# A change to a kernel

A Trainium2 kernel in raw Bass. Each change is traced through the code before it is run; then its result is given, and at the end why.

## The inputs

From the reference program:

~~~python
kernel_name = 'mk_sandwich_d1_jaxref_r8_28b76e'
_drawn_inputs = setup_inputs
def setup_inputs(seed: int=0):
    np.random.seed(seed)
    _w = jnp.asarray
    def _L0_attn_setup():
        import jax, jax.numpy as jnp
        import numpy as np
        N_HEAD = 32
        ROPE_BASE = 10000.0
        def _rope_cos_sin(T, n_elem, dtype):
            theta = 1.0 / ROPE_BASE ** (jnp.arange(0, n_elem, 2, dtype=dtype) / n_elem)
            seq_idx = jnp.arange(T, dtype=dtype)
            idx_theta = jnp.outer(seq_idx, theta)
            idx_theta2 = jnp.concatenate([idx_theta, idx_theta], axis=-1)
            return (jnp.cos(idx_theta2), jnp.sin(idx_theta2))
        def _apply_rope(x, cos, sin):
            d2 = x.shape[-1] // 2
            rot = jnp.concatenate([-x[..., d2:], x[..., :d2]], axis=-1)
            return x * cos + rot * sin
        key = jax.random.key(seed)
        k1, k2, k3, k4 = jax.random.split(key, 4)
        B, T, C = (1, 256, 512)
        s_in = 1.0 / np.sqrt(C)
        return {'x': jax.random.normal(k1, (B, T, C), jnp.float32), 'w_attn': jax.random.normal(k2, (3 * C, C), jnp.float32) * s_in, 'w_proj': jax.random.normal(k3, (C, C), jnp.float32) * s_in, 'adapter_wte': jax.random.normal(k4, (10, C), jnp.float32), 'gating': jnp.ones((1,), jnp.float32)}
    _L0_attn_in = _L0_attn_setup()
    def _L0_ffn_setup():
        import jax, jax.numpy as jnp
        import numpy as np
        D = 512
        F = 1376
        B, S = (4, 256)
        key = jax.random.key(seed)
        k_x, k_g, k_u, k_d = jax.random.split(key, 4)
        scale = 0.02
        return {'x': jax.random.normal(k_x, (B, S, D), dtype=jnp.float32), 'W_gate': jax.random.normal(k_g, (F, D), dtype=jnp.float32) * scale, 'W_up': jax.random.normal(k_u, (F, D), dtype=jnp.float32) * scale, 'W_down': jax.random.normal(k_d, (D, F), dtype=jnp.float32) * scale}
    _L0_ffn_in = _L0_ffn_setup()
    _d = {'L0_attn_x': _L0_attn_in['x'], 'L0_attn_w_attn': _L0_attn_in['w_attn'], 'L0_attn_w_proj': _L0_attn_in['w_proj'], 'L0_attn_adapter_wte': _L0_attn_in['adapter_wte'], 'L0_attn_gating': _L0_attn_in['gating'], 'L0_ffn_W_gate': _L0_ffn_in['W_gate'], 'L0_ffn_W_up': _L0_ffn_in['W_up'], 'L0_ffn_W_down': _L0_ffn_in['W_down']}
    _x0 = _d['L0_attn_x']
    _d['L0_attn_x'] = jax.random.normal(jax.random.fold_in(jax.random.key(seed), 1), (2, 1024, 512), dtype=_x0.dtype)
    del _x0
    return _d
def setup_inputs(seed=0):
    import zlib
    import numpy as np
    out = dict(_drawn_inputs(seed))
    spreads = {}
    factors = {}
    for name, (base, spread) in spreads.items():
        noise = np.random.default_rng([zlib.crc32(name.encode()), seed]).standard_normal(out[name].shape)
        drawn = base * np.exp(spread * noise) if base else spread * noise
        out[name] = jnp.asarray(drawn.astype(out[name].dtype))
    for name, factor in factors.items():
        out[name] = (out[name] * factor).astype(out[name].dtype)
    return out
~~~

## The kernel

This version passes the check below. Parts that the changes do not touch are left out, as marked.

~~~python
import concourse.bass as bass
from concourse import mybir
from concourse.alu_op_type import AluOpType as ALU
from contextlib import ExitStack
F32 = mybir.dt.float32
F32R = mybir.dt.float32r
BF16 = mybir.dt.bfloat16
ACT = mybir.ActivationFunctionType
AX = mybir.AxisListType
P = 128
B, T, C = 2, 1024, 512
H, D = 32, 16
HALF = D // 2
F = 1376
AT = 10
BLK = 512
NB = B * T // BLK
HB = T // BLK
TT = BLK // P
NT = B * T // P
CC = C // P
HG = 4
NHG = H // HG
NG = B * NHG
KT = T // P
KQ = 4 * D
KR = 96
VW = D + 1
HT = P // HALF
# ... lines 30 to 37 left out
NBUF = 3
# ... lines 39 to 47 left out
def wait_alone(engine, passed, sem, value):
    engine.wait_ge(sem, value)
    engine.sem_inc(passed, 1)
def split_matmuls(nc, out, pairs):
    last = None
    for k, (lh, ll, rh, rl) in enumerate(pairs):
        nc.tensor.matmul(out, lh, rh, start=k == 0, stop=False)
        nc.tensor.matmul(out, lh, rl, start=False, stop=False)
        last = nc.tensor.matmul(out, ll, rh, start=False, stop=k == len(pairs) - 1)
    return last
def over(ap, times, axis):
    shape = list(ap.shape)
    shape.insert(axis, times)
    return ap.unsqueeze(axis).to_broadcast(shape)
def stage_inputs(nc, semctx, passed, d, ident, minus_half):
# ... lines 63 to 70 left out
    with ExitStack() as ctx:
        def sb(name, shape, dt=F32):
            return ctx.enter_context(nc.sbuf_tensor(name, shape, dt))
# ... lines 74 to 93 left out
        xT_h, xT_l = sb("xT_h", [P, CC, BLK], F32R), sb("xT_l", [P, CC, BLK], F32R)
        qr = sb("qr", [P, 4, BLK])
        kr = sb("kr", [P, 2, 2, BLK])
        part_h, part_l = sb("part_h", [P, 2, 2, BLK], F32R), sb("part_l", [P, 2, 2, BLK], F32R)
# ... lines 98 to 104 left out
        ps_qk = ctx.enter_context(nc.psum_tensor("ps_qk", [P, 4, BLK], F32))
        ps_t = ctx.enter_context(nc.psum_tensor("ps_t", [P, 2, BLK], F32))
        ps_v = ctx.enter_context(nc.psum_tensor("ps_v", [P, C], F32))
        ps_a = ctx.enter_context(nc.psum_tensor("ps_a", [P, BLK], F32))
        block = ctx.enter_context(nc.Block())
        @block.sync
        def _(sp):
# ... lines 112 to 120 left out
            with sp.Fori(0, B) as b:
                for half in range(HB):
                    n = b * HB + half
                    for pair in range(4):
                        s, g = pair % 2, pair % 2
                        to = d["q_parts"] if pair < 2 else d["k_parts"]
                        use = n * 2 + pair // 2 + 1
                        for part, src, made in ((0, part_h, high), (1, part_l, low)):
                            sp.wait_ge(made[s], use)
                            for hf in range(2):
                                sp.dma_start(to[part, bass.ds(b * H + g * HT, HT), HALF * hf:HALF * (hf + 1),
                                                half * BLK:(half + 1) * BLK],
# ... lines 133 to 149 left out
        def _(pool):
# ... lines 151 to 168 left out
            with pool.Fori(0, B) as b:
                for half in range(HB):
                    n = b * HB + half
                    for pair in range(4):
                        s, use = pair % 2, n * 2 + pair // 2
                        r = qr[:, 2 * pair:2 * pair + 2] if pair < 2 else kr[:, s]
# ... lines 175 to 177 left out
                        if pair < 2:
                            pool.wait_ge(as_ps, TT * n)
                        pool.tensor_tensor(r[:, 0], rope_t[:, s, 0], rope_t[:, s, 1], op=ALU.subtract)
# ... lines 181 to 184 left out
                        pool.tensor_tensor(part_l[:, s], r, part_h[:, s].bitcast(F32), op=ALU.subtract)\
                            .then_inc(low[s], 1)
                    rstd_of(n + 1)
                    for tt in range(TT):
# ... lines 189 to 191 left out
                        pool.tensor_tensor(a_prob[:, tt % 2].rearrange("p (h a) -> p h a", a=AT), a_p[:, tt % 2],
                                           over(a_gain[:, tt % 2], AT, 2), op=ALU.mult).then_inc(as_prob, 1)
        @block.scalar
        def _(act):
# ... lines 196 to 207 left out
            with act.Fori(0, B) as b:
                for half in range(HB):
                    n = b * HB + half
# ... lines 211 to 213 left out
                    def high_of(pair):
                        s, use = pair % 2, n * 2 + pair // 2
# ... lines 216 to 218 left out
                        act.activation(part_h[:, s], qr[:, 2 * pair:2 * pair + 2] if pair < 2 else kr[:, s],
# ... lines 220 to 241 left out
                    for step in (high_of, 0), (high_of, 1), (high_of, 2), (exp_of, 0), (high_of, 3), (exp_of, 1), \
                            (v_of, 0), (pT_of, 0), (exp_of, 2), (v_of, 1), (ya_of, 0), (pT_of, 1), (exp_of, 3), \
                            (v_of, 2), (ya_of, 1), (pT_of, 2), (v_of, 3), (ya_of, 2), (pT_of, 3), (ya_of, 3):
                        step[0](step[1])
        @block.vector
        def _(dve):
            def stats_of(n, at):
# ... lines 249 to 251 left out
                wait_alone(dve, passed, stat_step, 2 * TT * n + TT)
# ... lines 253 to 257 left out
            def normalize(n, at):
                dve.wait_ge(x_rstd, n + 1)
                dve.wait_ge(xT_ps, CC * n)
                for tt in range(TT):
                    last = nc.vector.tensor_scalar(xn[:, tt], x[:, at, tt], meanvar[:, tt, 0:1], rstd[:, tt:tt + 1],
                                                   ALU.subtract, ALU.mult)
                last.then_inc(xn_ready, 1)
# ... lines 265 to 267 left out
            for k in range(8):
                dve.wait_ge(w_high, k + 1)
                cols = slice(k * P, (k + 1) * P)
                nc.vector.tensor_tensor(wqk_l[:, :, cols], wqk_raw[:, :, cols], wqk_h[:, :, cols].bitcast(F32),
                                        op=ALU.subtract).then_inc(w_low, 1)
            dve.wait_ge(w_high, 9)
            nc.vector.tensor_tensor(a_l[:], a_raw[:], a_h[:].bitcast(F32), op=ALU.subtract).then_inc(w_low, 1)
            dve.wait_ge(w_high, 10)
            nc.vector.tensor_tensor(wv_l[:], wv_raw[:], wv_h[:].bitcast(F32), op=ALU.subtract).then_inc(w_low, 1)
            dve.wait_ge(masks, 2)
            dve.wait_ge(ad_ps, 1)
            for t in range(4):
                last = nc.vector.tensor_tensor(ak[:, t], over(ps_a[:, 16 * t:16 * t + AT], HT, 1), head_of[:],
                                               op=ALU.mult)
            last.then_inc(ad_ready, 1)
            dve.wait_ge(ad_ps, 2)
            nc.vector.tensor_tensor(av[:], ps_v[0:A8, :].rearrange("p (g n) -> p g n", g=4),
                                    over(head_row[:].rearrange("p h w -> p (h w)"), 4, 1),
                                    op=ALU.mult).then_inc(ad_ready, 1)
            dve.wait_ge(x_in[1], 16 * (NB - 1))
            with dve.Fori(0, B) as b:
                for half in range(HB):
                    n = b * HB + half
                    for c in range(CC):
                        dve.wait_ge(xT_high, n * CC + c + 1)
                        nc.vector.tensor_tensor(xT_l[:, c], ps_t[:, c % 2], xT_h[:, c].bitcast(F32),
                                                op=ALU.subtract).then_inc(xT_low, 1)
                    def rope(pair):
                        s, use = pair % 2, n * 2 + pair // 2
                        cols = slice(half * BLK, (half + 1) * BLK)
                        dve.wait_ge(qk_ps[s], use + 1)
                        dve.wait_ge(rot[s], use)
                        if pair < 2:
                            dve.wait_ge(w_low, 8)
                        for k, (half_tile, table) in enumerate(((0, cos), (1, sin), (1, cos), (0, sin))):
                            last = nc.vector.tensor_tensor(rope_t[:, s, k], ps_qk[:, 2 * s + half_tile],
                                                           table[:, cols], op=ALU.mult)
                        last.then_inc(roped[s], 1)
                    def center(tt):
# ... lines 307 to 309 left out
                        nc.vector.tensor_reduce(a_max[:], scores, axis=AX.X, op=ALU.max).then_inc(as_step, 1)
                        dve.wait_ge(as_step, 3 * m + 1)
                        dve.wait_ge(as_prob, n * TT + max(tt - 1, 0))
                        nc.vector.tensor_tensor(a_p[:, tt % 2], scores, over(a_max[:], AT, 2), op=ALU.subtract)\
                            .then_inc(as_sub, 1)
                    def gain(tt):
                        m = n * TT + tt
                        dve.wait_ge(as_exp, m + 1)
                        nc.vector.tensor_reduce(a_sum[:], a_p[:, tt % 2], axis=AX.X, op=ALU.add)\
# ... lines 319 to 322 left out
                        nc.vector.tensor_scalar(a_gain[:, tt % 2], a_rcp[:], gate[:, 0:1], None, ALU.mult)\
# ... lines 324 to 331 left out
                    after = b * HB + 1 if half == 0 else (1 - b) * HB
# ... lines 333 to 340 left out
        def _(pe):
            pe.wait_ge(w_low, 9)
            for t in range(4):
                cols = slice(C + t * P, C + (t + 1) * P)
                last = split_matmuls(nc, ps_a[:, 16 * t:16 * t + AT],
                                     [(wqk_h[:, c, cols], wqk_l[:, c, cols], a_h[:, c], a_l[:, c])
                                      for c in range(CC)])
            last.then_inc(ad_ps, 1)
            pe.wait_ge(w_low, 10)
            pe.wait_ge(a8_ready, 2)
            split_matmuls(nc, ps_v[0:A8, :],
                          [(a8_h[:, c].rearrange("p h a -> p (h a)"), a8_l[:, c].rearrange("p h a -> p (h a)"),
                            wv_h[:, c], wv_l[:, c]) for c in range(CC)]).then_inc(ad_ps, 1)
            pe.wait_ge(ad_ready, 2)
            with pe.Fori(0, B) as b:
                for half in range(HB):
                    n = b * HB + half
                    pe.wait_ge(xn_ready, n + 1)
                    for c in range(CC):
                        if c == 0:
                            pe.wait_ge(aT_ready, TT * n)
                        elif c == 1:
                            pe.wait_ge(ya_ready[1], 2 * n)
                        else:
                            pe.wait_ge(xT_low, CC * n + c - 1)
                        for tt in range(TT):
                            last = nc.tensor.transpose(ps_t[:, c % 2, tt * P:(tt + 1) * P],
                                                       xn[:, tt, c * P:(c + 1) * P], ident[:])
                        last.then_inc(xT_ps, 1)
                    def qk(pair):
                        s, use = pair % 2, n * 2 + pair // 2
                        pe.wait_ge(roped[s], use)
                        for hf in range(2):
                            for c in range(CC):
                                if pair == 0 and hf == 0:
                                    pe.wait_ge(xT_low, CC * n + c + 1)
                                cols = slice((2 * pair + hf) * P, (2 * pair + hf + 1) * P)
                                for k, (w, xt) in enumerate(((wqk_h, xT_h), (wqk_h, xT_l), (wqk_l, xT_h))):
                                    last = nc.tensor.matmul(ps_qk[:, 2 * s + hf], w[:, c, cols], xt[:, c],
                                                            start=c == k == 0, stop=c == CC - 1 and k == 2)
                        last.then_inc(qk_ps[s], 1)
                    def values(tt):
                        if tt == 0:
                            pe.wait_ge(v_ready[1], 2 * n)
                        else:
                            pe.wait_ge(v_ready[(tt - 1) % 2], 2 * n + (tt - 1) // 2 + 1)
                        rows = slice(tt * P, (tt + 1) * P)
                        split_matmuls(nc, ps_v[:], [(xT_h[:, c, rows], xT_l[:, c, rows], wv_h[:, c], wv_l[:, c])
                                                    for c in range(CC)]).then_inc(v_ps, 1)
                    def a_scores(tt):
                        if tt == 0:
                            pe.wait_ge(rot[0], 2 * n + 1)
                            pe.wait_ge(rot[1], 2 * n + 1)
                        pe.wait_ge(as_sub, n * TT + tt)
                        rows = slice(tt * P, (tt + 1) * P)
                        for g in range(2):
                            for hf in range(2):
                                last = nc.tensor.matmul(ps_a[:, g * HT * AT:(g + 1) * HT * AT],
                                                        qr[:, 2 * g + hf, rows],
                                                        ak[:, 2 * g + hf].rearrange("p h a -> p (h a)"),
                                                        start=hf == 0, stop=hf == 1)
                        last.then_inc(as_ps, 1)
                    def a_transpose(tt):
                        pe.wait_ge(as_prob, n * TT + tt + 1)
                        if tt == 0:
                            pe.wait_ge(xT_low, CC * n + 3)
                        else:
                            pe.wait_ge(aT_ready, n * TT + tt)
                        for g in range(4):
                            last = nc.tensor.transpose(ps_t[0:A8, 0, g * P:(g + 1) * P],
                                                       a_prob[:, tt % 2, g * A8:(g + 1) * A8], ident[:])
                        last.then_inc(aT_ps, 1)
                    def a_values(tt):
                        pe.wait_ge(aT_ready, n * TT + tt + 1)
                        if tt == 0:
                            pe.wait_ge(xT_low, CC * n + 4)
                        else:
                            pe.wait_ge(ya_ready[(tt - 1) % 2], 2 * n + (tt - 1) // 2 + 1)
                        for g in range(4):
                            last = nc.tensor.matmul(ps_t[:, 1, g * P:(g + 1) * P], a_pT[:, tt % 2, g], av[:, g],
                                                    start=True, stop=True)
                        last.then_inc(ya_ps, 1)
                    for step in (qk, 0), (qk, 1), (qk, 2), (a_scores, 0), (qk, 3), (a_scores, 1), (values, 0), \
                            (a_transpose, 0), (a_scores, 2), (values, 1), (a_values, 0), (a_transpose, 1), \
                            (a_scores, 3), (values, 2), (a_values, 1), (a_transpose, 2), (values, 3), \
# ... lines 426 to 437 stand in the diff
        q_op = [sb(f"q_op{i}", [KR, HG, T], F32R) for i in range(NBUF)]
        k_op = [sb(f"k_op{i}", [KR, HG, T], F32R) for i in range(NBUF)]
        vg = [sb(f"vg{i}", [P, KT, HG * VW]) for i in range(NBUF)]
        zeros = sb("zeros", [2, HG * T])
        prob = sb("prob", [P, 3, HG, BLK])
        mx = sb("mx", [P, HG * KT])
        neg = sb("neg", [P, 2, HG * KT], F32R)
        neg_T = sb("neg_T", [P, NBUF, 2, HG * KT])
        y_sb = sb("y_sb", [P, 2, BLK])
        ps_m = ctx.enter_context(nc.psum_tensor("ps_m", [P, 2, T], F32))
        ps_s = ctx.enter_context(nc.psum_tensor("ps_s", [P, 3, BLK], F32))
# ... lines 449 to 467 stand in the diff
                sp.wait_ge(m_ready[buf], use + 1)
                for part in range(2):
                    row = q_op[buf][KQ + part:KQ + part + 1].rearrange("r h (i b q) -> r (h i) b q", b=4, q=32)
                    for quarter in range(4):
# ... lines 472 to 513 stand in the diff
                    y = HG * u + HG - 1
                    wait_alone(pool, passed, s_exp[y % 3], (HG * NU // 3) * n + y // 3 + 1)
# ... lines 516 to 528 stand in the diff
                        y = HG * u + h
                        cols = slice(max(j - TT * c, 0) * P, BLK)
                        act.wait_ge(s_ps[y % 3], (HG * NU // 3) * n + y // 3 + 1)
                        act.activation(prob[:, u % 3, h, cols], ps_s[:, y % 3, cols], ACT.Exp, scale=D ** -0.5)\
                            .then_inc(s_exp[y % 3], 1)
# ... lines 534 to 577 stand in the diff
                for lo in range(0, end, BLK):
                    hi = min(lo + BLK, max(end, lo + 2 * P))
                    nc.tensor.matmul(ps_m[:, a % 2, lo:hi], q, k_op[buf][:, h, lo:hi], start=True,
                                     stop=end > lo + BLK)
                nc.tensor.matmul(ps_m[:, a % 2, end - P:end], ident_b[:], causal[:], start=False, stop=True)\
                    .then_inc(a_ps[a % 2], 1)
            def score(n, buf, u, h):
                c, j = units[u]
                y = HG * u + h
                pe.wait_ge(s_exp[y % 3], (HG * NU // 3) * n + y // 3)
                lo = min(max(j - TT * c, 0), 2) * P
                nc.tensor.matmul(ps_s[:, y % 3, lo:BLK], k_op[buf][:, h, j * P:(j + 1) * P],
                                 q_op[buf][:, h, c * BLK + lo:(c + 1) * BLK], start=True, stop=True)\
                    .then_inc(s_ps[y % 3], 1)
            def product(n, buf, u):
                c, j = units[u]
                y = HG * u + HG - 1
                pe.wait_ge(s_exp[y % 3], (HG * NU // 3) * n + y // 3 + 1)
                if j >= TT * c:
                    done = sum(jj >= TT * cc for cc, jj in units[:u + 1])
                    pe.wait_ge(masked, HB * TT * n + done)
                if j == 0 and c == 0:
                    pe.wait_ge(y_ready[1], n)
                elif j == 0:
                    pe.wait_ge(y_ready[0], n + 1)
                cols = slice(max(j - TT * c, 0) * P, BLK)
                for h in range(HG):
# ... lines 605 to 628 stand in the diff
        raw_in*2 f_high f_low*2 wp_in wp_high wp_low y_in*2 yad_in*2 xr_in*2 y_ps*2 y_rcp y_norm*2 y_sum*2
        yT_ps*2 yT_high*2 yT_low*2 o_ps*2 o_step o_var o_rstd z_ready*2 x1_ready*2 x1_out*2""")
    with ExitStack() as ctx:
        def sb(name, shape, dt=F32):
            return ctx.enter_context(nc.sbuf_tensor(name, shape, dt))
        w_h, w_l = w_all
        wp_raw = sb("wp_raw", [P, CC, C])
        wp_h, wp_l = sb("wp_h", [P, CC, C], F32R), sb("wp_l", [P, CC, C], F32R)
        raw = sb("raw", [P, 2, W_PIECE])
        y_t = sb("y_t", [P, 2, NHG, P])
        ya = sb("ya_sb", [P, 2, C])
        xr = sb("xr", [P, 2, C])
        rcp = sb("rcp", [P, 2, H])
        y_n = sb("y_n", [P, 2, C])
        yT_h, yT_l = sb("yT_h", [P, 2, CC, P], F32R), sb("yT_l", [P, 2, CC, P], F32R)
        st, mv = sb("p_st", [P, 6]), sb("p_mv", [P, 2, 2])
        ve, rs = sb("p_ve", [P, 2]), sb("p_rs", [P, 2])
        z = sb("z", [P, 2, C])
        ps_y = ctx.enter_context(nc.psum_tensor("ps_yt", [P, 2, 2 * BLK], F32))
        ps_t = ctx.enter_context(nc.psum_tensor("ps_yT", [P, 2, BLK], F32))
        ps_o = ctx.enter_context(nc.psum_tensor("ps_o", [P, 2, BLK], F32))
        block = ctx.enter_context(nc.Block())
        def pipeline(engine, first, second, third):
            first(0, 0, 0)
            first(1, 1, 0)
            second(0, 0, 0)
            with engine.Fori(0, (NT - 2) // 2) as t:
                for k in range(2):
                    first(2 * t + k + 2, k, t + 1)
                    second(2 * t + k + 1, 1 - k, t + k)
                    third(2 * t + k, k, t)
            second(NT - 1, 1, NT // 2 - 1)
            third(NT - 2, 0, NT // 2 - 1)
            third(NT - 1, 1, NT // 2 - 1)
        def nothing(m, s, use):
            pass
        @block.sync
        def _(sp):
            sp.dma_start(wp_raw[:], d["wp"]).then_inc(wp_in, 16)
            with sp.Fori(0, B) as b:
                with sp.Fori(0, KT // 2) as t:
                    for s in range(2):
                        use = b * (KT // 2) + t
                        m = b * KT + t * 2 + s
                        sp.wait_ge(y_ps[s], use)
                        sp.dma_start(y_t[:, s], d["y_groups"][bass.ds(b * NHG, NHG), :, bass.ds(t * (2 * P) + s * P, P)]
                                     .rearrange("g p q -> p g q")).then_inc(y_in[s], 16)
                        sp.wait_ge(y_sum[s], use)
                        sp.dma_start(ya[:, s], d["ya"][m]).then_inc(ya_in[s], 16)
                        sp.wait_ge(w_low[s], use)
                        sp.dma_start(raw[:, s], d["w_ffn"][:, bass.ds(m * W_PIECE, W_PIECE)]).then_inc(raw_in[s], 16)
                        sp.wait_ge(x1_ready[s], use)
                        sp.dma_start(xr[:, s], d["x_tiles"][m]).then_inc(x_in[s], 16)
        @block.gpsimd
        def _(pool):
            def add_adapter(m, s, use):
                pool.wait_ge(y_norm[s], use + 1)
                pool.wait_ge(ya_in[s], 16 * use + 16)
                pool.tensor_tensor(y_n[:, s], y_n[:, s], ya[:, s], op=ALU.add).then_inc(y_sum[s], 1)
            def residual(m, s, use):
                pool.wait_ge(o_var, m + 1)
                pool.tensor_tensor(rs[:, s:s + 1], ve[:, s:s + 1], minus_half[:, 0:1], op=ALU.pow).then_inc(o_rstd, 1)
                pool.wait_ge(z_ready[s], use + 1)
                pool.wait_ge(x_in[s], 16 * use + 16)
                pool.tensor_tensor(z[:, s], z[:, s], xr[:, s], op=ALU.add).then_inc(x1_ready[s], 1)
            pipeline(pool, add_adapter, nothing, residual)
        @block.scalar
        def _(act):
            act.wait_ge(wp_in, 16)
            act.activation(wp_h[:], wp_raw[:], ACT.Copy).then_inc(wp_high, 1)
            def high(m, s, use):
                act.wait_ge(yT_ps[s], use + 1)
                act.wait_ge(o_ps[s], use)
                act.activation(yT_h[:, s], ps_t[:, s].rearrange("p (c q) -> p c q", c=CC), ACT.Copy)\
                    .then_inc(yT_high[s], 1)
            def weights_and_store(m, s, use):
                act.wait_ge(raw_in[s], 16 * use + 16)
                act.activation(w_h[:, bass.ds(m * W_PIECE, W_PIECE)], raw[:, s], ACT.Copy).then_inc(w_high, 1)
                act.wait_ge(x1_ready[s], use + 1)
                act.dma_start(d["x1"][m], z[:, s]).then_inc(x1_out[s], 16)
# ... lines 709 to 712 left out
        def _(dve):
            dve.wait_ge(wp_high, 1)
            nc.vector.tensor_tensor(wp_l[:], wp_raw[:], wp_h[:].bitcast(F32), op=ALU.subtract).then_inc(wp_low, 1)
            def divide(m, s, use):
# ... lines 717 to 722 left out
                nc.vector.tensor_tensor(y_n[:, s].rearrange("p (h w) -> p h w", w=D), y[:, :, 0:D],
                                        over(rcp[:, s], D, 2), op=ALU.mult).then_inc(y_norm[s], 1)
            def low(m, s, use):
                dve.wait_ge(yT_high[s], use + 1)
                nc.vector.tensor_tensor(yT_l[:, s], ps_t[:, s].rearrange("p (c q) -> p c q", c=CC),
                                        yT_h[:, s].bitcast(F32), op=ALU.subtract).then_inc(yT_low[s], 1)
            def normalize(m, s, use):
# ... lines 730 to 733 left out
                wait_alone(dve, passed, o_step, 2 * m + 1)
# ... lines 735 to 739 left out
                nc.vector.tensor_tensor(w_l[:, cols], raw[:, s], w_h[:, cols].bitcast(F32), op=ALU.subtract)\
# ... lines 741 to 743 left out
                nc.vector.tensor_scalar(z[:, s], ps_o[:, s], mv[:, s, 0:1], rs[:, s:s + 1],
                                        ALU.subtract, ALU.mult).then_inc(z_ready[s], 1)
            pipeline(dve, divide, low, normalize)
        @block.tensor
        def _(pe):
            def to_tokens(m, s, use):
                pe.wait_ge(y_in[s], 16 * use + 16)
                pe.wait_ge(y_norm[s], use)
                for g in range(NHG):
                    last = nc.tensor.transpose(ps_y[:, s, g * P:(g + 1) * P], y_t[:, s, g], ident[:])
                last.then_inc(y_ps[s], 1)
            def to_width(m, s, use):
                pe.wait_ge(y_sum[s], use + 1)
                pe.wait_ge(yT_low[s], use)
                for c in range(CC):
                    last = nc.tensor.transpose(ps_t[:, s, c * P:(c + 1) * P], y_n[:, s, c * P:(c + 1) * P], ident[:])
                last.then_inc(yT_ps[s], 1)
# ... lines 761 to 767 left out
def stage_feed_forward(nc, semctx, passed, d, ident, minus_half, w_all):
# ... lines 769 to 772 left out
    with ExitStack() as ctx:
        def sb(name, shape, dt=F32):
            return ctx.enter_context(nc.sbuf_tensor(name, shape, dt))
# ... lines 776 to 781 left out
        xT_h, xT_l = sb("x2T_h", [P, 2, CC, BLK], F32R), sb("x2T_l", [P, 2, CC, BLK], F32R)
        sl = sb("sl", [P, 2, BLK])
        hf = sb("hf", [P, 2, BLK])
        hT_h, hT_l = sb("hT_h", [P, 2, BLK], F32R), sb("hT_l", [P, 2, BLK], F32R)
        zz = sb("zz", [P, 2, C])
        res = sb("res", [P, 2, C])
        ps_g = ctx.enter_context(nc.psum_tensor("ps_g", [P, BLK], F32))
        ps_u = ctx.enter_context(nc.psum_tensor("ps_u", [P, BLK], F32))
        ps_t = ctx.enter_context(nc.psum_tensor("ps_f", [P, 2, BLK], F32))
        ps_d = ctx.enter_context(nc.psum_tensor("ps_d", [P, TT, C], F32))
        block = ctx.enter_context(nc.Block())
        AHEAD = 6
        def blocks(engine, front, main):
            front(0, 0, 0)
            with engine.Fori(0, NB // 2) as t:
# ... lines 797 to 802 left out
        def _(sp):
            def load(n, s, at):
                sp.dma_start(x1[:], d["x1_blocks"][at]).then_inc(x1_in, 16)
            def main(n, k, t, after):
                wait_alone(sp, passed, f_ps, CC * (n + 1))
                load(n + 1, 1 - k, after)
# ... lines 809 to 824 left out
            blocks(sp, load, main)
# ... lines 826 to 844 left out
        def _(act):
# ... lines 846 to 851 left out
            def main(n, k, t, after):
                for f in range(NF):
# ... lines 854 to 861 left out
                    if 0 <= f - AHEAD < CC:
                        high(n + 1, 1 - k, f - AHEAD)
            blocks(act, front, main)
        @block.vector
        def _(dve):
            def stats(n):
# ... lines 868 to 871 left out
                wait_alone(dve, passed, f_stat, 2 * TT * n + TT)
# ... lines 873 to 877 left out
            def normalize(n):
                dve.wait_ge(f_rstd, n + 1)
                for tt in range(TT):
                    last = nc.vector.tensor_scalar(x1[:, tt], x1[:, tt], mv[:, tt, 0:1], rs[:, tt:tt + 1],
                                                   ALU.subtract, ALU.mult)
                last.then_inc(f_norm, 1)
            def low(n, s, c):
                dve.wait_ge(f_high[c % 2], 2 * n + c // 2 + 1)
                nc.vector.tensor_tensor(xT_l[:, s, c], ps_t[:, c % 2], xT_h[:, s, c].bitcast(F32),
                                        op=ALU.subtract).then_inc(f_low[c % 2], 1)
# ... lines 888 to 892 left out
            def main(n, k, t, after):
                for f in range(NF):
# ... lines 895 to 899 left out
                    nc.vector.tensor_tensor(hf[0:w, s], sl[0:w, s], ps_u[0:w], op=ALU.mult).then_inc(h_mul[s], 1)
                    dve.wait_ge(h_high[s], use + 1)
                    nc.vector.tensor_tensor(hT_l[0:w, s], hf[0:w, s], hT_h[0:w, s].bitcast(F32),
                                            op=ALU.subtract).then_inc(h_low[s], 1)
# ... lines 904 to 907 left out
                    if 0 <= f - AHEAD < CC:
                        low(n + 1, 1 - k, f - AHEAD)
# ... lines 910 to 913 left out
                wait_alone(dve, passed, d_stat, 2 * TT * n + TT)
# ... lines 915 to 920 left out
                for tt in range(TT):
                    s, use = tt % 2, 2 * n + tt // 2
                    dve.wait_ge(out_ready[s], use)
                    nc.vector.tensor_scalar(zz[:, s], ps_d[:, tt], dmv[:, tt, 0:1], drs[:, tt:tt + 1],
                                            ALU.subtract, ALU.mult).then_inc(zz_ready[s], 1)
# ... lines 926 to 928 left out
        def _(pe):
            def transposes(n, s, c):
                pe.wait_ge(f_low[c % 2], 2 * n + c // 2)
                pe.wait_ge(f_norm, n + 1)
                for tt in range(TT):
                    last = nc.tensor.transpose(ps_t[:, c % 2, tt * P:(tt + 1) * P], x1[:, tt, c * P:(c + 1) * P],
                                               ident[:])
                last.then_inc(f_ps, 1)
# ... lines 937 to 943 left out
            def main(n, k, t, after):
                def down(f):
# ... lines 946 to 950 left out
                    for tt in range(TT):
                        q = slice(tt * P, (tt + 1) * P)
                        for j, (a, b) in enumerate(((hT_h, w_h), (hT_h, w_l), (hT_l, w_h))):
                            last = nc.tensor.matmul(ps_d[:, tt], a[0:w, s, q], b[0:w, cols],
                                                    start=f == j == 0, stop=f == NF - 1 and j == 2)
                    last.then_inc(dn[s], 1)
                pe.wait_ge(f_low[1], 2 * n + 2)
                for f in range(NF):
# ... lines 959 to 966 left out
                    if 0 <= f - AHEAD < CC:
                        transposes(n + 1, 1 - k, f - AHEAD)
                down(NF - 1)
            blocks(pe, front, main)
def build(nc, x, wqk, wv, wp, w_ffn, adapter, gating, cos, sin, out):
    with ExitStack() as ctx:
        def dram(name, shape, dt=F32):
            return nc.dram_tensor(name, shape, dt, kind="Internal").ap()
        d = {
# ... lines 976 to 987 left out
            "v_groups": dram("v_groups", [NG, P, KT, HG * VW]),
            "ya": dram("ya", [NT, P, C]),
            "y_groups": dram("y_groups", [NG, P, T]),
# ... lines 991 to 993 left out
        ident = ctx.enter_context(nc.sbuf_tensor("ident", [P, P], F32))
# ... lines 995 to 997 left out
        const, passed = names(ctx, nc, "const passed")
# ... lines 999 to 1011 left out
        stage_inputs(nc, ctx, passed, d, ident, minus_half)
        stage_attention(nc, ctx, passed, d, ident_b, causal)
        w_all = [ctx.enter_context(nc.sbuf_tensor(f"w_ffn_{part}", [P, W_ALL], F32R)) for part in ("high", "low")]
        stage_project(nc, ctx, passed, d, ident, minus_half, w_all)
        stage_feed_forward(nc, ctx, passed, d, ident, minus_half, w_all)
def kernel(**inputs):
# ... lines 1018 to 1023 left out
    down = np.zeros((NF * P, C), np.float32)
# ... lines 1025 to 1032 left out
    arrays = {
# ... lines 1034 to 1037 left out
        "w_ffn": np.ascontiguousarray(np.concatenate(flat, axis=1)),
# ... lines 1039 to 1048 left out
~~~

## The check

Each version is built for the chip and then run in the instruction-level simulator with its race detector on. The run must end, and the outputs must be finite and agree with the reference within bounds. A version can fail by a data race, a semaphore race, a deadlock, NaN or inf, wrong values, a read of memory that it has not written, or a refusal by the build. The simulator fills memory that was never written with NaN and refuses most reads of bytes that still belong to an earlier tile. The race detector takes semaphore waits and drains, with what follows from them, as order. Queue order serves between TensorE's matmuls and transposes, except in the row-tile case below; on another engine it does not order a compute instruction's write after an earlier compute instruction's read, whatever the distance. It also counts as data races, when nothing orders them, two engines on one PSUM bank and 32-partition quadrant, reads included; two matmuls from different row tiles of one tiling mode into one bank and quadrant; and two Pool instructions in which different Q7 cores both read or both write the same 16 partitions, the cores being counted from each operand's start partition. A wait on an engine's compute instruction covers its earlier compute instructions. Most reads of SBUF or PSUM bytes last written under another tensor's name are refused, padding included.

## Change 1, to the kernel above

~~~diff
--- before.py
+++ after.py
@@ -426,12 +426,19 @@
                             (a_values, 2), (a_transpose, 3), (a_values, 3):
                         step[0](step[1])
 def stage_attention(nc, semctx, passed, d, ident_b, causal):
-    (op_const, op_in, max_in, a_ps, a_read, m_neg, m_low, m_ready, s_ps, s_exp, masked, pv, pv_zero,
+    (zeros_ready, q_const, k_const, op_in, max_in, a_ps, a_read, m_neg, m_low, m_ready, s_ps, s_exp, masked, pv, pv_zero,
      y_ready, y_out) = names(semctx, nc, """
-        op_const op_in*3 max_in*3 a_ps*2 a_read*2 m_neg m_low m_ready*3 s_ps*3 s_exp*3 masked pv*3 pv_zero
+        zeros_ready q_const k_const op_in*3 max_in*3 a_ps*2 a_read*2 m_neg m_low m_ready*3 s_ps*3 s_exp*3 masked pv*3 pv_zero
         y_ready*2 y_out*2""")
     units = [(c, j) for c in range(HB) for j in range(TT * (c + 1))]
     NU, NA = len(units), KT * HG
+    tiles = [(i, h) for h in range(HG) for pair in zip(reversed(range(KT)), range(KT // 2)) for i in pair]
+    beside = (2, 3, 3, 3, 2, 2, 2, 3, 3, 3, 3, 3)
+    AHEAD = 9
+    EARLY = sum(beside[AHEAD:])
+    def tiles_beside(u):
+        first = sum(beside[AHEAD:u]) if u >= AHEAD else EARLY + sum(beside[:u])
+        return list(range(first, first + beside[u]))
     with ExitStack() as ctx:
         def sb(name, shape, dt=F32):
             return ctx.enter_context(nc.sbuf_tensor(name, shape, dt))
@@ -449,19 +456,24 @@
         ps_y = ctx.enter_context(nc.psum_tensor("ps_y", [P, BLK], F32))
         block = ctx.enter_context(nc.Block())
         def steps(engine, step):
-            step(-1, -1, True, False)
-            with engine.Fori(0, (NG - 1) // NBUF) as t:
-                for k in range(NBUF):
-                    step(t * NBUF + k, k, True, True, t)
-            step(NG - 1, (NG - 1) % NBUF, False, True, (NG - 1) // NBUF)
+            step(0, 0, 0, NG - 1)
+            with engine.Fori(0, (NG - 3) // NBUF) as t:
+                for k in range(1, NBUF + 1):
+                    step(t * NBUF + k, k % NBUF, t + k // NBUF, 2)
+            for n in range((NG - 3) // NBUF * NBUF + 1, NG):
+                step(n, n % NBUF, n // NBUF, NG - 1 - n)
         @block.sync
         def _(sp):
-            def load(n, buf):
+            def load(n, buf, first=False):
                 for rows in range(4):
                     at = slice(rows * D, (rows + 1) * D)
                     for to, src, part in ((q_op, "q_parts", rows // 2), (k_op, "k_parts", rows % 2)):
                         sp.dma_start(to[buf][at].bitcast(F32), d[src][part, bass.ds(n * HG, HG)].rearrange("h w t -> w h t"))\
                             .then_inc(op_in[buf], 16)
+                if first:
+                    sp.wait_ge(q_const, buf + 1)
+                    sp.wait_ge(k_const, 2 * buf + 2)
+                    sp.wait_ge(zeros_ready, 1)
                 sp.dma_start(q_op[buf][KQ:KQ + 2].rearrange("r h t -> r (h t)").bitcast(F32), zeros[:]).then_inc(op_in[buf], 16)
                 sp.dma_start(vg[buf][:], d["v_groups"][n]).then_inc(op_in[buf], 16)
             def maxima(buf, use):
@@ -472,42 +484,32 @@
                         at = slice(32 * quarter, 32 * quarter + 32)
                         sp.dma_start(row[:, :, quarter].bitcast(F32), neg_T[at, buf, part])\
                             .then_inc(max_in[buf], 16)
-            def sp_step(n, k, more, t):
-                if more:
-                    sp.wait_ge(pv[2], (NU // 3) * n)
-                    load(n + 2, (k + 2) % NBUF)
-                maxima((k + 1) % NBUF, t + (k + 1) // NBUF)
-                store_y(n)
-            def store_y(n):
-                for c in range(HB):
-                    sp.wait_ge(y_ready[c], n + 1)
-                    sp.dma_start(d["y_groups"][n, :, c * BLK:(c + 1) * BLK], y_sb[:, c]).then_inc(y_out[c], 16)
-            sp.wait_ge(op_const, 13)
-            load(0, 0)
-            load(1, 1)
+            def store_y(n, c):
+                sp.wait_ge(y_ready[c], n + 1)
+                sp.dma_start(d["y_groups"][n, :, c * BLK:(c + 1) * BLK], y_sb[:, c]).then_inc(y_out[c], 16)
+            def step(n, buf, use, left):
+                if left >= 2:
+                    if left < NG - 1:
+                        sp.wait_ge(pv[(NU - 1) % 3], (NU // 3) * n)
+                    load(n + 2, (buf + 2) % NBUF, left == NG - 1)
+                store_y(n, 0)
+                if left >= 1:
+                    maxima((buf + 1) % NBUF, use + (buf + 1) // NBUF)
+                store_y(n, 1)
+            load(0, 0, True)
+            load(1, 1, True)
             maxima(0, 0)
-            last = (NG - 1) // NBUF - 1
-            with sp.Fori(0, last) as t:
-                for k in range(NBUF):
-                    sp_step(t * NBUF + k, k, True, t)
-            for k in range(NBUF):
-                sp_step(last * NBUF + k, k, last * NBUF + k + 2 < NG, last)
-            store_y(NG - 1)
+            steps(sp, step)
             for c in range(HB):
                 sp.wait_ge(y_out[c], 16 * NG)
         @block.gpsimd
         def _(pool):
-            pool.memset(zeros[:], 0.0).then_inc(op_const, 1)
             for buf in range(NBUF):
-                pool.memset(q_op[buf][KQ:KR].bitcast(F32), 0.0).then_inc(op_const, 1)
-                pool.memset(k_op[buf][KQ:KR].bitcast(F32), 0.0).then_inc(op_const, 1)
-            pool.wait_ge(op_const, 7)
-            for buf in range(NBUF):
-                pool.memset(k_op[buf][KQ:KQ + 2].bitcast(F32), 1.0).then_inc(op_const, 2)
-            def step(n, k, with_max, with_exp, t=0):
-                if not with_exp:
-                    return
-                seen = 0
+                pool.memset(k_op[buf][KQ:KR].bitcast(F32), 0.0).then_inc(k_const, 1)
+                pool.wait_ge(k_const, 2 * buf + 1)
+                pool.memset(k_op[buf][KQ:KQ + 2].bitcast(F32), 1.0).then_inc(k_const, 1)
+            wait_alone(pool, passed, k_const, 2 * NBUF)
+            def step(n, buf, use, left):
                 for u, (c, j) in enumerate(units):
                     if j < TT * c:
                         continue
@@ -516,13 +518,10 @@
                     at = prob[:, u % 3, :, (j - TT * c) * P:(j - TT * c + 1) * P]
                     pool.affine_select(out=at, in_=at, compare_op=ALU.is_ge, fill=0.0, base=0,
                                        pattern=[[0, HG], [1, P]], channel_multiplier=-1).then_inc(masked, 1)
-                    seen += 1
             steps(pool, step)
         @block.scalar
         def _(act):
-            def step(n, k, with_max, with_exp, t=0):
-                if not with_exp:
-                    return
+            def step(n, buf, use, left):
                 for u, (c, j) in enumerate(units):
                     act.wait_ge(pv[u % 3], (NU // 3) * n + u // 3)
                     for h in range(HG):
@@ -534,44 +533,58 @@
             steps(act, step)
         @block.vector
         def _(dve):
+            nc.vector.memset(zeros[:], 0.0).then_inc(zeros_ready, 1)
+            for buf in range(NBUF):
+                nc.vector.memset(q_op[buf][KQ:KR].bitcast(F32), 0.0).then_inc(q_const, 1)
             nc.vector.memset(ps_y[:], 0.0).then_inc(pv_zero, 1)
             def take_y(n, c):
                 u = units.index((c, TT * (c + 1) - 1))
                 dve.wait_ge(pv[u % 3], (NU // 3) * n + u // 3 + 1)
                 dve.wait_ge(y_out[c], 16 * n)
                 nc.vector.tensor_copy(y_sb[:, c], ps_y[:]).then_inc(y_ready[c], 1)
-            def step(n, k, with_max, with_exp, t=0):
-                for a in range(NA):
-                    if with_max:
-                        i, h = a // HG, a % HG
-                        dve.wait_ge(a_ps[a % 2], (NA // 2) * (n + 1) + a // 2 + 1)
-                        if a == 0:
-                            dve.wait_ge(m_low, n + 1)
-                        nc.vector.tensor_reduce(mx[:, h * KT + i:h * KT + i + 1], ps_m[:, a % 2, 0:(i + 1) * P],
-                                                axis=AX.X, op=ALU.max).then_inc(a_read[a % 2], 1)
-                    if with_exp and a == 14:
+            def max_of(n, a):
+                i, h = tiles[a]
+                dve.wait_ge(a_ps[a % 2], (NA // 2) * n + a // 2 + 1)
+                if a == 0:
+                    dve.wait_ge(m_low, n)
+                nc.vector.tensor_reduce(mx[:, h * KT + i:h * KT + i + 1], ps_m[:, a % 2, 0:(i + 1) * P],
+                                        axis=AX.X, op=ALU.max).then_inc(a_read[a % 2], 1)
+            def maxima(n, buf, use):
+                dve.wait_ge(a_read[1], (NA // 2) * (n + 1))
+                nc.vector.tensor_scalar(neg[:, 0], mx[:], -1.0, None, ALU.mult).then_inc(m_neg, 1)
+                dve.wait_ge(m_neg, n + 1)
+                nc.vector.scalar_tensor_tensor(out=neg[:, 1], in0=mx[:], scalar=-1.0,
+                                               in1=neg[:, 0].bitcast(F32), op0=ALU.mult, op1=ALU.subtract)\
+                    .then_inc(m_low, 1)
+                dve.wait_ge(m_low, n + 1)
+                dve.wait_ge(max_in[buf], 128 * use)
+                nc.vector.transpose(neg_T[:, buf].rearrange("p a m -> p (a m)"),
+                                    neg[:].rearrange("p a m -> p (a m)").bitcast(F32)).then_inc(m_ready[buf], 1)
+                dve.wait_ge(m_ready[buf], use + 1)
+            def step(n, buf, use, left):
+                for u in range(NU):
+                    ahead = 2 if u >= AHEAD else 1
+                    if left >= ahead:
+                        for a in tiles_beside(u):
+                            max_of(n + ahead, a)
+                    if u == 0 and left < NG - 1:
+                        take_y(n - 1, 1)
+                    if u == TT:
                         take_y(n, 0)
-                if with_max:
-                    buf, use = (k + 1) % NBUF, t + (k + 1) // NBUF
-                    dve.wait_ge(a_read[1], (NA // 2) * (n + 2))
-                    nc.vector.tensor_scalar(neg[:, 0], mx[:], -1.0, None, ALU.mult).then_inc(m_neg, 1)
-                    dve.wait_ge(m_neg, n + 2)
-                    nc.vector.scalar_tensor_tensor(out=neg[:, 1], in0=mx[:], scalar=-1.0,
-                                                   in1=neg[:, 0].bitcast(F32), op0=ALU.mult, op1=ALU.subtract)\
-                        .then_inc(m_low, 1)
-                    dve.wait_ge(m_low, n + 2)
-                    dve.wait_ge(max_in[buf], 128 * use)
-                    nc.vector.transpose(neg_T[:, buf].rearrange("p a m -> p (a m)"),
-                                        neg[:].rearrange("p a m -> p (a m)").bitcast(F32)).then_inc(m_ready[buf], 1)
-                    dve.wait_ge(m_ready[buf], use + 1)
-                if with_exp:
-                    take_y(n, 1)
+                    if u == AHEAD - 1 and left >= 1:
+                        maxima(n + 1, (buf + 1) % NBUF, use + (buf + 1) // NBUF)
+            for a in range(NA):
+                max_of(0, a)
+            maxima(0, 0, 0)
+            for a in range(EARLY):
+                max_of(1, a)
             steps(dve, step)
+            take_y(NG - 1, 1)
         @block.tensor
         def _(pe):
             pe.wait_ge(pv_zero, 1)
             def max_tile(n, buf, a):
-                i, h = a // HG, a % HG
+                i, h = tiles[a]
                 pe.wait_ge(a_read[a % 2], (NA // 2) * n + a // 2)
                 q = q_op[buf][:, h, i * P:(i + 1) * P]
                 end = (i + 1) * P
@@ -605,24 +618,28 @@
                     last = nc.tensor.matmul(ps_y[32 * h:32 * h + VW, cols], vg[buf][:, j, h * VW:(h + 1) * VW],
                                             prob[:, u % 3, h, cols], start=j == 0, stop=j == TT * (c + 1) - 1)
                 last.then_inc(pv[u % 3], 1)
-            def step(n, k, with_max, with_exp, t=0):
-                todo = list(range(NA)) if with_max else []
-                buf, next_buf = k % NBUF, (k + 1) % NBUF
-                if with_max:
-                    pe.wait_ge(op_in[next_buf], 160 * (t + (k + 1) // NBUF + 1))
-                if with_exp:
-                    pe.wait_ge(max_in[buf], 128 * (t + 1))
-                    for u in range(NU):
-                        for h in range(HG):
-                            score(n, buf, u, h)
-                            if todo and (h < 3 and HG * u + h - u < NA):
-                                max_tile(n + 1, next_buf, todo.pop(0))
-                        if u:
-                            product(n, buf, u - 1)
-                    product(n, buf, NU - 1)
-                for a in todo:
-                    max_tile(n + 1, next_buf, a)
+            def step(n, buf, use, left):
+                pe.wait_ge(max_in[buf], 128 * (use + 1))
+                for u in range(NU):
+                    ahead = 2 if u >= AHEAD else 1
+                    todo = tiles_beside(u) if left >= ahead else []
+                    of = (buf + ahead) % NBUF
+                    if u == AHEAD and todo:
+                        pe.wait_ge(op_in[of], 160 * (use + (buf + 2) // NBUF + 1))
+                    for h in range(HG):
+                        score(n, buf, u, h)
+                        if todo:
+                            max_tile(n + ahead, of, todo.pop(0))
+                    if u:
+                        product(n, buf, u - 1)
+                    elif left < NG - 1:
+                        product(n - 1, (buf - 1) % NBUF, NU - 1)
+            for n, count in ((0, NA), (1, EARLY)):
+                pe.wait_ge(op_in[n], 160)
+                for a in range(count):
+                    max_tile(n, n, a)
             steps(pe, step)
+            product(NG - 1, (NG - 1) % NBUF, NU - 1)
 def stage_project(nc, semctx, passed, d, ident, minus_half, w_all):
     (raw_in, w_high, w_low, wp_in, wp_high, wp_low, y_in, ya_in, x_in, y_ps, y_rcp, y_norm, y_sum,
      yT_ps, yT_high, yT_low, o_ps, o_step, o_var, o_rstd, z_ready, x1_ready, x1_out) = names(semctx, nc, """
~~~

### Trace

1. The diff, hunk by hunk.
 - Names: `op_const` becomes `zeros_ready`, `q_const`, `k_const`. New tables are `tiles`, `beside`, `AHEAD`, `EARLY`, `tiles_beside`.
 - `steps`: step 0, a `Fori` over three steps, then a static tail, with arguments `(n, buf, use, left)`.
 - SP: `load` gets one-time waits; `step` reorders load, stores and `maxima`.
 - Pool: only `k_op` constants remain, then `wait_alone`.
 - ACT: the signature changes and the guard `if not with_exp: return` goes.
 - DVE: memsets of `zeros` and `q_op`; `max_of`, `maxima` and `take_y` are rescheduled (`mx`, `neg`, `neg_T`, `y_sb`, `ps_m`, `ps_y`).
 - PE: max tiles run up to two groups ahead, and the last product of a group moves into the next step.

2. Constants. NG = 16, NU = 12, NA = 32, NU//3 = 4. The `Fori` runs (16-3)//3 = 4 trips, k = 1..3, so n = 1..12. The tail is n = 13, 14, 15 with left 2, 1, 0. For k = 3, buf is 0 and use is t+1, which is n//3. Tail: 13 gives buf 1 use 4, 14 gives buf 2 use 4, 15 gives buf 0 use 5. All are consistent. The two semaphore name lists both hold 17 entries in the same order.

3. Does `tiles` cover everything? Per head i = 7,0,6,1,5,2,4,3, giving 8 × 4 = 32 pairs. `beside` sums to 2+3+3+3+2+2+2+3+3+3+3+3 = 32, and EARLY = 9. For u = 9, 10, 11 the tiles start at 0, 3, 6; for u = 0..8 they run 9..31. At most 3 tiles meet 4 values of h, so `todo.pop(0)` always empties the list. `mx[:, h * KT + i...]` keeps its layout, so the transposed rows keep their meaning.

4. PE and DVE tile order. Both do (0, 0..31), (1, 0..8), then 9..31 of n+1 and 0..8 of n+2 in step n. The guards `left >= ahead` agree: step 14 does only u < 9, step 15 none. `max_tile` waits `a_read` for 16n + a//2, the previous tile of that parity; `max_of` waits `a_ps` for 16n + a//2 + 1. For n = 1, a = 0 that is a_read[0] >= 16 and a_ps[0] >= 17, exact. The two `ps_m` slots hold two banks each, so PE and DVE never share one.

5. Short tile after long: could stale PSUM be read? Tile i = 0 writes columns 0:256 with start and adds the causal term on 0:128; DVE reads 0:128. Tile i = 4 writes 0:512 and 512:768, each starting its own bank, and DVE reads 0:640. Every column read was freshly started.

6. `mx` and `neg` on DVE. `maxima(n)` waits a_read[1] >= 16(n+1). The last tile, a = 31, is odd, so this wait covers all 32 reductions. In step n it stands at u = 8, after tile 31 of n+1. `max_of(n+2, 0)` at u = 9 waits m_low >= n+2, which `maxima(n+1)` raises after both readers of `mx`; the first of these is covered by m_neg. `neg` is reused only after the m_ready wait. `neg_T[:, buf]` waits max_in >= 128*use, eight DMAs of 16 per use. Initially `max_of(1, 0)` needs m_low >= 1, supplied by `maxima(0, 0, 0)`. These are closed.

7. Constants reaching PE. Pool writes 0 over `k_op[buf][64:96]`, waits 2*buf+1, writes 1 over 64:66, and reaches 2*buf+2. Values rise only from Pool, so no other engine's increment can meet a wait. DVE memsets `zeros` and the three `q_op` tails; start partition 64 with 32 partitions is a plain SBUF write. SP waits all three semaphores before the `zeros` DMA, and PE waits op_in >= 160, which that DMA is part of. Hence rows 66..95 of both operands, written once, are ordered before `max_tile`. The earlier eight DMAs touch rows 0..63 only and need no constant. load(2, 2, True) in step 0 has q_const >= 3 and k_const >= 6, which are the totals reached.

8. Can load(n+2) overwrite a live buffer? It targets (n-1)%3 and waits pv[2] >= 4n, the count made by product(n-1, 11). That product now comes in step n after the scores of u = 0. Older scores and tiles of group n-1 precede it on TensorE, and matmuls complete in program order. `vg` is read last by this same product. Meanwhile step n uses buffer n, then n+1 and n+2; the first tile of n+2 waits op_in >= 160*(use+(buf+2)//3+1). For n = 1 that is op_in[0] >= 320, the second load of buffer 0. For n = 13: buffer 0, use 4+1, 960 = 6 × 160, loads 0,3,6,9,12,15. Correct.

9. Zero rows against maxima rows. Max tiles need rows 64:66 of q_op equal to zero. `maxima` DMAs on SP wait m_ready, which follows every tile of that group, so neither tile reads nor the zero DMA overlap them. The previous use's max_in writes were awaited by PE before scores, and then pv orders the reload.

10. Does the delayed product deadlock? Step n, u = 0: score(n,0,0) needs s_exp[0] >= 16n, where exp y = 45 of n-1 is count 16. ACT exp(n-1, 11) needs pv[2] >= 4(n-1)+3, product(n-1, 8), issued at u = 9. ACT exp(n,0) needs pv[0] >= 4n, product(n-1, 9), issued at u = 10. So score h = 3 gets its free slot. exp(n,2) needs product(n-1, 11), issued at the end of u = 0 before its own scores. That product's mask count is 8(n-1)+8, and Pool has been fed by ACT. It proceeds.

11. `ps_y` hand-over. DVE in step n does the tiles of u = 0, then take_y(n-1, 1) with pv[2] >= 4n; PE issues that product after the same tiles. product(n, 0) at u = 1 waits y_ready[1] >= n, and DVE already stands at that copy. At u = 4, take_y(n, 0) waits pv[0] >= 4n+2, product(n, 3), issued at PE's u = 4; product(n, 4) waits y_ready[0] >= n+1. PE and DVE do not touch this bank together. The copy reads all 128 partitions, filled by the initial memset, which pv_zero guards.

12. SP against the others. Step n: load(n+2), store_y(n,0), maxima for n+1, store_y(n,1). The last blocks until DVE's step n+1, u = 0, which needs PE in step n+1, which needs max_in of n+1; that was issued before the block. load(n+3) follows and is needed only at u = 9. take_y(n,1) needs y_out[1] >= 16n, store (n-1, 1), already queued. No cycle appears.

13. Ends. Step 0 skips take_y and the product of n-1 by `left < NG - 1`. After step 15, PE issues product(15, 11) on buffer 0, and DVE waits pv[2] >= 64, equal to 4 × 16. SP needs y_ready[1] >= 16 and y_out 16 × 16. Totals agree.

14. Builder side. SBUF and PSUM tensors are unchanged, and two semaphores are added, 34 here; the total is not visible. Whether `names` objects to a repeated name lies in left-out lines. `wait_alone` on Pool only raises `passed`, as elsewhere.

15. Weighing. The riskiest new access is the reload of buffer (n-1)%3 while product(n-1, 11) is delayed into step n. It is closed by `sp.wait_ge(pv[(NU - 1) % 3], (NU // 3) * n)`. No fault was met in counts, ordering or cycles, so the forecast is a pass.

Verdict before the run: it passes the check (chance of passing: 90 in 100).

### Result

The version passed the check.

## Why change 1 passed

A near version failed with a data race:

~~~text
RaceCondition: Serialization hazard (Pool instruction with Q7 core 0 writing SBUF partitions 64-79 then Pool instruction with Q7 core 4 writing SBUF partitions 64-79): the earlier instruction is Pool instruction #95 and engine Pool is only synchronized with Pool instructions through #94 when the current instruction issues; two Q7 cores both reading, or both writing, the same 16 SBUF partitions at the same time can corrupt data and hang the Pool engine (seen on trn2 hardware). Make the Pool engine wait for the earlier instruction's completion before it issues the current one.
Earlier instruction:
[cut]
~~~

From that version to this one:

~~~diff
--- before.py
+++ after.py
@@ -509,4 +509,5 @@
                 pool.wait_ge(k_const, 2 * buf + 1)
                 pool.memset(k_op[buf][KQ:KQ + 2].bitcast(F32), 1.0).then_inc(k_const, 1)
+            wait_alone(pool, passed, k_const, 2 * NBUF)
             def step(n, buf, use, left):
                 for u, (c, j) in enumerate(units):
~~~

The easiest place to break is the hand-over on Pool from the constants to `affine_select`. The last constant is `pool.memset(k_op[buf][KQ:KQ + 2].bitcast(F32), 1.0)` for buffer 2. It starts at partition 64, so Q7 core 0 writes 64-79. `affine_select` works on `prob`, which starts at partition 0, so there core 4 writes 64-79.

The message states the rule, and the check repeats it: two cores writing the same 16 partitions need a wait for the earlier instruction. The GPSIMD page adds that consecutive Pool instructions are no barrier between cores.

In the kernel before the change, `sp.wait_ge(op_const, 13)` (1 + 6 + 6) put every constant before the first load, and so before the first exponentials that Pool waits for. Now `load(0, 0, True)` and `load(1, 1, True)` require `k_const` only up to 2 and 4. The wait for 6 belongs to `load(n + 2, ...)` in step 0, on which the first mask does not depend.

`wait_alone(pool, passed, k_const, 2 * NBUF)` restores the order, because the sixth increment is the last memset's. The near version differs by that line alone and fails with core 0 then core 4 on 64-79. The message prints no buffer names; the pair is likely this memset and the first `affine_select`.

On a chip. No chip run of this version is shown, and a pass in the simulator leaves that open.

The trace in hindsight. The forecast was right, but the closest risk was not closed. Step 7 followed the constants to SP and PE and never asked which Q7 cores write partitions 64-79; step 15 ranked the buffer reload as the riskiest access.

Step 14 is false twice. "`wait_alone` on Pool only raises `passed`" is wrong: it first executes `engine.wait_ge(sem, value)`, here `k_const` at 6, the wait that orders the masks. "34 here" is wrong: the name list gives 33 semaphores.

Step 14 also left the body of `names` open, in left-out lines; the pass shows that it accepts this list. The pass agrees with the counts of steps 4, 8 and 10 to 13 in the simulator.

To carry over. When one global wait on constants is split into per-buffer waits, check on Pool that the last constant is still waited for before an instruction with another start partition lets a different Q7 core write the same 16 partitions.
